# A change to a kernel

A Trainium2 kernel in raw Bass. Each change is traced through the code before it is run; then its result is given, and at the end why.

## The inputs

From the reference program:

~~~python
kernel_name = 'mk_hybrid_d1_jaxref_r4_6a0e86'
~~~

The reference program's inputs, by name, type and shape:

~~~text
L0_attn_a_x: float32 [4, 1024, 256]
L0_attn_a_w_qkv: float32 [768, 256]
L0_attn_a_w_gated: float32 [256, 256]
L0_attn_a_w_proj: float32 [256, 256]
L0_attn_a_gn_weight: float32 [256]
L0_attn_a_gn_bias: float32 [256]
L0_attn_b_time_maa_x: float32 [256]
L0_attn_b_time_maa_wkvrg: float32 [5, 256]
L0_attn_b_tm_w1: float32 [256, 160]
L0_attn_b_tm_w2: float32 [5, 32, 256]
L0_attn_b_time_decay: float32 [256]
L0_attn_b_td_w1: float32 [256, 64]
L0_attn_b_td_w2: float32 [64, 256]
L0_attn_b_time_faaaa: float32 [16, 16]
L0_attn_b_Wr: float32 [256, 256]
L0_attn_b_Wk: float32 [256, 256]
L0_attn_b_Wv: float32 [256, 256]
L0_attn_b_Wg: float32 [256, 256]
L0_attn_b_Wo: float32 [256, 256]
L0_attn_b_ln_w: float32 [256]
L0_attn_b_ln_b: float32 [256]
L0_ffn_Wg: float32 [8, 256]
L0_ffn_bg: float32 [8]
L0_ffn_w1: float32 [8, 512, 256]
L0_ffn_w2: float32 [8, 256, 256]
~~~

## The kernel

This version passes the check below. Parts that the changes do not touch are left out, as marked.

~~~python
from contextlib import ExitStack
import concourse.bass as bass
from concourse import mybir
ALU = mybir.AluOpType
ACT = mybir.ActivationFunctionType
F32 = mybir.dt.float32
BF16 = mybir.dt.bfloat16
AX = mybir.AxisListType.X
P = 128
C = 256
KT = C // P
B, T = 4, 1024
# ... lines 13 to 17 left out
BANK = 512
# ... lines 19 to 21 left out
def moments(dve, stats, scratch, mean, vare, step, first, n):
    even, odd = stats[:, :, 0:3], stats[:, :, 3:6]
    total, apart, squares = scratch[:, 0, :], scratch[:, 1, :], scratch[:, 2, :]
    dve.tensor_tensor(total, even[:, :, 1], odd[:, :, 1], ALU.add).then_inc(step, 1)
    dve.tensor_tensor(apart, even[:, :, 1], odd[:, :, 1], ALU.subtract).then_inc(step, 1)
    dve.tensor_tensor(squares, even[:, :, 2], odd[:, :, 2], ALU.add).then_inc(step, 1)
# ... lines 28 to 36 left out
def retention(nc, held, semaphores, d, x, x_loaded, x_stats, w_split, home):
    with ExitStack() as ctx:
# ... lines 39 to 184 left out
        with nc.Block() as block:
# ... lines 186 to 276 left out
            def _(act):
# ... lines 278 to 316 left out
                def normed(b, n):
# ... lines 318 to 320 left out
                    for k in range(KT):
                        act.activation(ynorm[:, k, n * HALF:(n + 1) * HALF], yt[:, b % 2, k, n * HALF:(n + 1) * HALF],
                                       ACT.Identity, bias=gn_shift[:, k:k + 1], scale=gn_scale[:, k:k + 1]) \
# ... lines 324 to 347 left out
            def _(pe):
# ... lines 349 to 386 left out
                def gate(i):
                    pe.wait_ge(v_ready, (i + 1) * 3)
                    for m in range(KT):
                        for k in range(KT):
                            mm = pe.matmul(ps_g[:, m * P:(m + 1) * P], w_gate[:, k, m * P:(m + 1) * P], xnt[:, i % 2, k, :],
                                           start=(k == 0), stop=(k == KT - 1))
                    mm.then_inc(gate_in_psum, 1)
# ... lines 394 to 464 left out
                for i in range(TILES):
# ... lines 466 to 482 left out
                    gate(i)
# ... lines 484 to 705 left out
def experts(nc, held, semaphores, used, d, x, ln_stats, w_split, name, xn_rows, y_rows, xs_loaded, ys_stored, home, weight, rec_loaded, first_rows, out=None):
    with ExitStack() as ctx:
# ... lines 708 to 861 left out
        with nc.Block() as block:
# ... lines 863 to 1119 left out
            def _(dve):
# ... lines 1121 to 1277 left out
                def gate(n, u):
                    dve.wait_ge(silu_ready, n + 1)
                    dve.tensor_tensor(act_in[:, u % 2, :], silu_g[:, u % 2, :], ps_h[:, u % 2, FF:2 * FF], ALU.mult) \
                        .then_inc(act_ready, 1)
# ... lines 1282 to 1292 left out
                def turn_of_loop(turn):
                    for n in range(turn * UNROLL, min((turn + 1) * UNROLL, NTILES)):
                        gate(n, n % UNROLL)
# ... lines 1296 to 1339 left out
TC = 512
CT = TC // P
CPB = T // TC
CHUNKS = B * CPB
def recurrence(nc, held, semaphores, used, d, x, x_stats, y_rows, home, weight, rec_loaded, first_rows, name="rec"):
    with ExitStack() as ctx:
# ... lines 1346 to 1364 left out
        ident, mean_m, same_head, earlier = const("ident"), const("head_mean"), const("same_head"), const("earlier")
# ... lines 1366 to 1372 left out
        eps = sb("eps", [P, 1])
# ... lines 1374 to 1411 left out
        square = sb("square", [P, KT, TC])
        hidden = square[:, 0, :]
        hidden_g = square[0:2 * LORA, 1, :]
        silu_g = sb("silu_g", [P, KT, TC])
        k_rows = silu_g[:].rearrange("p k t -> p (k t)").rearrange("p (i c) -> p i c", i=CT)
        core = ps("core", [P, 4, BANK])
        Y0, U0 = 2 * KT * SUB, 2 * KT * SUB + 2 * SUB
        even = ps("even", [P, KT, BANK])
        odd = ps("odd", [P, KT, BANK])
        even_columns = even[:].rearrange("p k t -> p (k t)")
# ... lines 1422 to 1441 left out
        mix_scaled = sem("mix_scaled")
# ... lines 1443 to 1479 left out
        var_in_psum = sem("var_in_psum")
        log_ready = sem("log_ready")
# ... lines 1482 to 1489 left out
        W_1, W_0, V_0, V_1, K_0, R_0, K_1, R_1, G_0, G_1 = range(1, 11)
        MIXES = 10
# ... lines 1492 to 1510 left out
        with nc.Block() as block:
            @block.sync
            def _(sp):
                for s in used:
                    sp.sem_clear(s)
                for c in range(1, CHUNKS):
# ... lines 1517 to 1521 left out
                sp.wait_ge(ys_loaded, (CHUNKS - 1) * 32)
# ... lines 1523 to 1526 left out
            def _(pool):
# ... lines 1528 to 1542 left out
                def add_token(c, position, tile, kt):
                    pool.wait_ge(mix_scaled, c * MIXES + position)
# ... lines 1545 to 1572 left out
                for n in range(-2, CHUNKS + 1):
                    now, ahead, behind = 0 <= n < CHUNKS, 0 <= n + 1 < CHUNKS, n >= 1
                    if behind:
                        sum_y(n - 1)
                    if now:
                        carry(n)
                    if ahead:
                        add_token(n + 1, W_1, mixed["w"], 1)
                        add_token(n + 1, W_0, mixed["w"], 0)
                        add_token(n + 1, V_0, mixed["v"], 0)
                        add_token(n + 1, V_1, mixed["v"], 1)
                    if now:
                        add_near_1(n)
                    if ahead:
                        add_token(n + 1, K_0, mixed["k"], 0)
                        add_token(n + 1, R_0, mixed["r"], 0)
                    if now:
                        add_near_23(n)
                    if ahead:
                        add_token(n + 1, K_1, mixed["k"], 1)
                        add_token(n + 1, R_1, mixed["r"], 1)
                        add_token(n + 1, G_0, mixed_g[(n + 1) % 2], 0)
                        add_token(n + 1, G_1, mixed_g[(n + 1) % 2], 1)
                    if n == -2:
                        rstd_of_first(0)
                        rstd_of_first(1)
                        pool.memset(eps[:], EPS).then_inc(zeroed, 1)
# ... lines 1600 to 1602 left out
                    elif n + 2 < CHUNKS:
                        rstd_of(n + 2)
            @block.scalar
            def _(act):
                def norm(c):
                    if c >= 1:
                        act.wait_ge(ln_rstd, 2 * c)
                    for i in range(CT):
                        if c == 0:
                            act.wait_ge(first_rstd, 2 * (2 * i // CT + 1))
                        act.activation(xn[:, i, :], x[:, c * CT + i, :], ACT.Identity, bias=offset[:, i:i + 1],
                                       scale=rstd[:, i:i + 1]).then_inc(xn_ready, 1)
                def tokens(c):
                    last = no_token[:] if c % CPB == 0 else xnt[:, :, TC:TC + 1]
                    if c > 0:
                        act.wait_ge(mix_ready, c * MIXES)
# ... lines 1619 to 1624 left out
                    act.activation(xnt[:, :, 1:TC + 1].rearrange("p k (i t) -> p i k t", i=2),
                                   even[:].rearrange("p i (k t) -> p i k t", k=KT), ACT.Copy).then_inc(xnt_ready, 1)
                def hidden_out(c):
                    act.wait_ge(hidden_in_psum, c + 1)
                    if c >= 2:
                        act.wait_ge(normed, (c - 1) * KT)
                    act.activation(hidden, odd[:, 0, :], ACT.Tanh).then_inc(hidden_ready, 1)
                    act.activation(hidden_g, odd[0:2 * LORA, 1, :], ACT.Tanh).then_inc(hidden_ready, 1)
                def hidden_d_out(c):
                    act.wait_ge(d_in_psum, c + 1)
                    act.activation(hidden_d[:], odd[:, 0, :], ACT.Tanh).then_inc(hidden_d_ready, 1)
                def decay_of(c):
                    act.wait_ge(decay_in_psum, c + 1)
                    if c > 0:
                        act.wait_ge(chain, (c - 1) * CHAIN + R2)
                    for kt in range(KT):
                        act.activation(w[1][:, kt, :], even[:, kt, :], ACT.Exp, bias=decay[:, kt:kt + 1]) \
                            .then_inc(decay_out, 1)
                    act.wait_ge(decay_out, (c + 1) * KT)
                    act.activation(w[1][:], w[1][:], ACT.Exp, scale=-1.0).then_inc(decay_ready, 1)
                def k_out(c):
                    act.wait_ge(k_in_psum, (c + 1) * KT)
                    act.activation(k[:], even[:], ACT.Copy).then_inc(k_ready, 1)
                def r_out(c):
                    act.wait_ge(r_in_psum, c + 1)
                    act.activation(r[:], even[:], ACT.Copy).then_inc(r_ready, 1)
                def v_out(c):
                    act.wait_ge(v_in_psum, c + 1)
                    act.activation(v[:].rearrange("p i c -> p (i c)"), odd_columns, ACT.Copy).then_inc(v_ready, 1)
                def v_heads_out(c):
                    act.wait_ge(v_ready, c * 2 + 1)
                    act.activation(own_columns(v_flat, 0, CT * NH),
                                   v[:].rearrange("p i (n two e) -> p (i n) two e", two=2, e=HD), ACT.Copy).then_inc(v_ready, 1)
                def vt_out(c):
                    act.wait_ge(vt_in_psum, c + 1)
                    act.activation(vt[:].rearrange("p k (h t) -> p (k h) t", h=2), core[:, :, 0:Y0], ACT.Copy).then_inc(vt_ready, 1)
                def silu(c, kt):
                    act.wait_ge(g_in_psum, c * KT + kt + 1)
                    act.wait_ge(u_in_psum, c + 1)
                    act.activation(silu_g[:, kt, :], odd[:, kt, :], ACT.Silu).then_inc(silu_ready, 1)
                def square_out(c):
                    act.wait_ge(y_summed, (c + 1) * KT)
                    if c >= 1:
                        act.wait_ge(normed, c * KT)
                    if c + 1 < CHUNKS:
# ... lines 1670 to 1679 stand in the diff
                def k8_rest(c):
                    act.wait_ge(chain, c * CHAIN + K4)
                    copy(c, blocks(k_8, 4)[:, :, 1, :], blocks(k, 4)[:, :, 1, :])
                def k12_rest(c):
                    copy(c, blocks(k_12, 8)[:, :, 1, 0:4], blocks(k, 8)[:, :, 1, 0:4])
                def k16_rest(c):
                    act.wait_ge(chain, c * CHAIN + K8)
                    act.wait_ge(k_copied, c * COPIES + K8_REST)
                    copy(c, blocks(k_16, 8)[:, :, 1, :], blocks(k_8, 8)[:, :, 1, :])
                sixteens_of_64 = k_16[:].rearrange("p k (b s i) -> p (k b) s i", s=4, i=16)
                def k32_rest(c):
                    act.wait_ge(chain, c * CHAIN + K16)
                    act.wait_ge(k_copied, c * COPIES + K16_REST)
                    copy(c, k_32[:].rearrange("p k b i -> p (k b) i")[:, :, 16:32], sixteens_of_64[:, :, 1, :])
                def k64_rest(c):
                    copy(c, k_64[:].rearrange("p k (b s i) -> p (k b) s i", s=4, i=16)[:, :, 3, :], sixteens_of_64[:, :, 3, :])
                def parted(into, source):
                    for e in range(HEADS):
                        act.activation(into(e), source, ACT.Copy, scale=one_of[:, e:e + 1]).then_inc(r_parted, 1)
                def r4_parted(c):
                    act.wait_ge(chain, c * CHAIN + R4)
                    parted(lambda e: r_4p[:, :, e, :, :], r[:].rearrange("p k (b i) -> p k b i", i=16)[:, :, :, 4:16])
                def r16_parted(c):
                    act.wait_ge(chain, c * CHAIN + R16)
                    parted(lambda e: r_16p[:, :, e, :, :], r[:].rearrange("p k (b two i) -> p k b two i", two=2, i=16)[:, :, :, 1, :])
                def r32_parted(c):
                    act.wait_ge(chain, c * CHAIN + R32)
                    parted(lambda e: r_32p[:, :, e, :, :], r[:].rearrange("p k (b two i) -> p k b two i", two=2, i=32)[:, :, :, 1, :])
                def mult_out(c):
                    act.wait_ge(chain, c * CHAIN + W64)
                    if c == 0:
                        act.wait_ge(zeroed, N_ZEROED)
                    else:
                        act.wait_ge(state_ready, c)
                    act.activation(s_mult[:, :, :, 1:SPC + 1], w[64][:].unsqueeze(2).to_broadcast([P, KT, PAIR, SPC]), ACT.Copy) \
                        .then_inc(s_mult_ready, 1)
                def k_rows_out(c):
                    act.wait_ge(k_rows_in_psum, c + 1)
                    if c >= 1:
                        act.wait_ge(gated, c * KT)
                    act.activation(k_rows.rearrange("p i c -> p (i c)"), even_columns, ACT.Copy).then_inc(k_rows_ready, 1)
                def y_raw(c, i):
                    act.wait_ge(y_in_psum, c * CT + i + 1)
                    if i < 2:
                        act.wait_ge(probs_ready, c * CT + i + 3)
                    if i == 0 and c > 0:
                        act.wait_ge(out_in_psum, c)
                    own = slice(Y0 + i % 2 * SUB, Y0 + i % 2 * SUB + SUB)
                    act.activation(y[:, :, i * P:(i + 1) * P].rearrange("p k (h t) -> p h k t", h=2),
# ... lines 1729 to 1738 stand in the diff
                        y_raw(n - 1, 3)
                    if now:
                        r_out(n)
                    if behind:
                        square_out(n - 1)
                        silu(n - 1, 0)
                        silu(n - 1, 1)
                        act.preload_act_table_set("natural_log_exp_and_others")
                    if ahead:
                        tokens(n + 1)
                    if now:
                        v_out(n)
                        k8_rest(n)
                    if behind:
                        if n == 1:
                            act.wait_ge(zeroed, N_ZEROED)
                        log(n - 1)
                    if now:
                        vt_out(n)
                    if behind:
                        root(n - 1)
                    if now:
                        r4_parted(n)
                    if ahead:
                        if n == -1:
                            act.wait_ge(rec_loaded, 32)
                        act.preload_act_table_set("exp_and_others")
                    if now:
                        k12_rest(n)
                    if ahead:
                        hidden_out(n + 1)
                    if now:
                        k16_rest(n)
                        r16_parted(n)
                        k32_rest(n)
                        r32_parted(n)
                        k64_rest(n)
                        k_rows_out(n)
                        v_heads_out(n)
                    if now:
                        mult_out(n)
                    if ahead:
                        hidden_d_out(n + 1)
                    if now:
                        y_raw(n, 0)
                    if ahead:
                        decay_of(n + 1)
                    if now:
# ... lines 1787 to 1789 left out
            def _(pe):
                def rows_of(g):
                    return slice(g * PAIR, (g + 1) * PAIR)
                def transpose_x(c):
# ... lines 1794 to 1796 left out
                    for i in range(CT):
                        if c == 0:
                            pe.wait_ge(xn_ready, i + 1)
                        for kt in range(KT):
                            mm = pe.transpose(even[:, i // 2, kt * C + i % 2 * P:kt * C + i % 2 * P + P],
                                              xn[:, i, kt * P:(kt + 1) * P], ident[:])
                    mm.then_inc(xt_in_psum, 1)
                def linear(bank, weights, source, columns):
                    for kt in range(KT):
                        mm = pe.matmul(bank, weights[:, kt, columns], source[:, kt, :], start=(kt == 0), stop=(kt == KT - 1))
                    return mm
                def hiddens(c):
                    if c == 0:
                        pe.wait_ge(xnt_ready, 1)
                        keep_going(odd[:, 1, :], 14)
                    pe.wait_ge(mixed_x_ready, (c + 1) * KT)
                    if c >= 1:
                        pe.wait_ge(v_ready, (c - 1) * 2 + 1)
                    linear(odd[:, 0, :], tm_w1, mixed["w"], slice(0, P))
                    linear(odd[0:2 * LORA, 1, :], tm_w1, mixed["w"], slice(P, P + 2 * LORA)).then_inc(hidden_in_psum, 1)
                def deltas(into, first, kt):
                    for f in (first, first + 1):
                        mm = pe.matmul(into[:, f - first, :], tm_w2[LORA * f:LORA * (f + 1), kt * P:(kt + 1) * P],
                                       hidden[LORA * f:LORA * (f + 1), :], start=True, stop=True)
                    mm.then_inc(delta_in_psum, 1)
                def deltas_wv_1(c):
                    if c >= 1:
                        pe.wait_ge(near_v, c * 4)
                    pe.wait_ge(hidden_ready, c * 2 + 2)
                    deltas(odd, 0, 1)
                def deltas_wv_0(c):
                    if c >= 2:
                        pe.wait_ge(x_added, c - 1)
                    elif c == 1:
                        pe.wait_ge(near_v, 2)
                    else:
                        pe.wait_ge(xnt_ready, 1)
                    deltas(even, 0, 0)
                def deltas_kr_0(c):
                    pe.wait_ge(mix_scaled, c * MIXES + V_1)
                    deltas(odd, 2, 0)
                def deltas_kr_1(c):
                    if c >= 1:
                        pe.wait_ge(k_rows_ready, c)
                    else:
                        pe.wait_ge(mix_scaled, V_0)
                    deltas(even, 2, 1)
                def deltas_g(c):
                    pe.wait_ge(hidden_d_ready, c + 1)
                    for kt in range(KT):
                        mm = pe.matmul(odd[:, kt, :], tm_w2_g[LORA * kt:LORA * (kt + 1), kt * P:(kt + 1) * P],
                                       hidden_g[LORA * kt:LORA * (kt + 1), :], start=True, stop=True)
# ... lines 1849 to 1860 stand in the diff
                def keys(c, m):
                    if m == 0:
                        pe.wait_ge(mix_ready, c * MIXES + K_1)
                        pe.wait_ge(decay_out, (c + 1) * KT)
                    linear(even[:, m, :], w_of["k"], mixed["k"], slice(m * P, (m + 1) * P)).then_inc(k_in_psum, 1)
                def receptances(c):
                    pe.wait_ge(mix_ready, c * MIXES + R_1)
                    pe.wait_ge(k_ready, c + 1)
                    for m in range(KT):
                        mm = linear(even[:, m, :], w_of["r"], mixed["r"], slice(m * P, (m + 1) * P))
                    mm.then_inc(r_in_psum, 1)
                def values(c):
                    pe.wait_ge(mix_ready, c * MIXES + V_1)
                    if c == 0:
                        pe.wait_ge(w_v_centred, 1)
                        pe.wait_ge(mix_scaled, G_1)
                    else:
                        pe.wait_ge(silu_ready, c * KT)
                    for i in range(CT):
                        for kt in range(KT):
                            mm = pe.matmul(odd[:, i // 2, i % 2 * C:(i % 2 + 1) * C], mixed["v"][:, kt, i * P:(i + 1) * P],
                                           w_of["v"][:, kt, :], start=(kt == 0), stop=(kt == KT - 1))
                    mm.then_inc(v_in_psum, 1)
                def transpose_v(c):
                    pe.wait_ge(v_ready, c * 2 + 1)
                    if c == 0:
                        pe.wait_ge(core_zeroed, 1)
                    else:
                        pe.wait_ge(y_out, c * CT)
                    for i in range(CT):
                        for kt in range(KT):
                            mm = pe.transpose(core[:, 2 * kt + i // 2, i % 2 * P:i % 2 * P + P], v[:, i, kt * P:(kt + 1) * P],
                                              ident[:])
                    mm.then_inc(vt_in_psum, 1)
                def gate(c, kt):
                    pe.wait_ge(mix_ready, c * MIXES + G_1)
                    if c + 1 < CHUNKS:
                        pe.wait_ge(mix_scaled, (c + 1) * MIXES + G_1)
                    else:
                        pe.wait_ge(near_v, c * 4 + 4)
# ... lines 1901 to 1911 stand in the diff
                    for kt in range(KT):
                        mm = pe.matmul(into[:, kt, 0:3 * FOURS], same_head[:], source[:, kt, :, :], start=True, stop=True)
                    mm.then_inc(near_in_psum, 1)
                def near_1_sum(c):
                    pe.wait_ge(chain, c * CHAIN + NEAR_1)
                    pe.wait_ge(near_v, c * 4 + 1)
                    near(c, even, near_1)
                def near_23_sum(c):
                    pe.wait_ge(chain, c * CHAIN + NEAR_3)
                    if c + 1 < CHUNKS:
                        pe.wait_ge(hidden_ready, (c + 2) * 2)
                    else:
                        pe.wait_ge(v_ready, c * 2 + 1)
                    near(c, odd, near_23)
                def scores_of(g, kt):
                    return core[:, KT * g + kt, 0:Y0].rearrange("p (e t) -> p e t", e=HEADS)
                def channels_of(g):
                    return slice(g * OWN, (g + 1) * OWN)
                def scores_by_4(c, i):
                    if i == 0:
                        pe.wait_ge(vt_ready, c + 1)
                    else:
                        pe.wait_ge(probs_ready, c * CT + i)
                    if i == 2:
                        pe.wait_ge(u_masked, (c + 1) * 2)
                    if i == 3:
                        pe.wait_ge(y_out, c * CT + 1)
                    pe.wait_ge(chain, c * CHAIN + K12)
                    pe.wait_ge(k_copied, c * COPIES + K12_REST)
                    pe.wait_ge(r_parted, c * PARTS + HEADS)
                    for kt in range(KT):
                        for n, keys_to in ((1, k), (2, k_8), (3, k_12)):
                            for h in range(2):
                                first = i * P + h * SUB
                                for g in range(P // OWN):
                                    into = scores_of(g, kt)[h * SUB:(h + 1) * SUB].rearrange("p e (b q j) -> p e b q j", q=4, j=4)
                                    pe.matmul(into[:, :, :, n, :], keys_to[channels_of(g), kt, first:first + SUB],
                                              r_4p[channels_of(g), kt, :, first // 16:first // 16 + 4, (n - 1) * 4:n * 4],
                                              start=True, stop=True)
                def scores_by_16(c, i):
                    pe.wait_ge(k_copied, c * COPIES + K16_REST)
                    pe.wait_ge(r_parted, c * PARTS + 2 * HEADS)
                    for kt in range(KT):
                        for h in range(2):
                            for half in range(2):
                                first = i * P + h * SUB + half * 32
                                rows = slice(h * SUB + half * 32, h * SUB + half * 32 + 16)
                                for g in range(P // OWN):
                                    pe.matmul(scores_of(g, kt)[rows, :, half * 32 + 16:half * 32 + 32],
                                              k_16[channels_of(g), kt, first:first + 16], r_16p[channels_of(g), kt, :, first // 32, :],
                                              start=True, stop=True)
                def scores_by_32(c, i):
                    pe.wait_ge(k_copied, c * COPIES + K32_REST)
                    pe.wait_ge(chain, c * CHAIN + K32)
                    pe.wait_ge(r_parted, c * PARTS + PARTS)
                    for kt in range(KT):
                        for h in range(2):
                            for g in range(P // OWN):
                                mm = pe.matmul(scores_of(g, kt)[h * SUB:h * SUB + 32, :, 32:64], k_32[channels_of(g), kt, 2 * i + h, :],
                                               r_32p[channels_of(g), kt, :, 2 * i + h, :], start=True, stop=True)
                    mm.then_inc(score_in_psum, 1)
# ... lines 1973 to 1983 stand in the diff
                    mm.then_inc(k_rows_in_psum, 1)
                def additions(c):
                    pe.wait_ge(k_rows_ready, c + 1)
                    pe.wait_ge(score_in_psum, c * CT + 2)
                    for i in range(CT):
                        for kt in range(KT):
                            for h in range(2):
                                rows = slice(h * SUB, (h + 1) * SUB)
                                for g in range(GROUPS):
                                    own = slice(kt * P + g * PAIR, kt * P + (g + 1) * PAIR)
                                    mm = pe.matmul(core[rows_of(g), KT * h + kt, U0 + i * PAIR:U0 + (i + 1) * PAIR],
                                                   k_rows[rows, i, own], v[rows, i, own], start=True, stop=True)
                    mm.then_inc(u_in_psum, 1)
                def outputs(c, i):
                    pe.wait_ge(state_ready, c + 1)
                    pe.wait_ge(chain, c * CHAIN + R64)
                    pe.wait_ge(v_ready, (c + 1) * 2)
                    if i < 2:
                        pe.wait_ge(score_in_psum, c * CT + i + 3)
                    else:
                        pe.wait_ge(probs_ready, c * CT + CT)
                        pe.wait_ge(y_out, c * CT + i)
                    own_y = slice(Y0 + i % 2 * SUB, Y0 + i % 2 * SUB + SUB)
                    for e in range(2):
                        for kt in range(KT):
                            for h in range(2):
                                rows = slice(h * SUB, (h + 1) * SUB)
                                for g in range(GROUPS):
                                    pe.matmul(core[rows_of(g), KT * h + kt, own_y],
                                              v_heads[rows, i, kt * HPT + 2 * g + e, :],
                                              probs[rows, i % 2, KT * (g // 2) + kt, g % 2 * 2 + e, :],
                                              start=(e == 0), stop=False)
                    for h in range(2):
                        for kt in range(KT):
                            for g in range(GROUPS):
                                mm = pe.matmul(core[rows_of(g), KT * h + kt, own_y], state[rows_of(g), kt, :, 2 * i + h],
                                               r[rows_of(g), kt, i * P + h * SUB:i * P + (h + 1) * SUB], start=False, stop=True)
                    mm.then_inc(y_in_psum, 1)
                def variance(c):
                    pe.wait_ge(square_ready, c + 1)
                    if c + 2 < CHUNKS:
                        pe.wait_ge(xnt_ready, c + 3)
                    elif c + 1 < CHUNKS:
                        pe.wait_ge(r_ready, CHUNKS)
# ... lines 2028 to 2035 stand in the diff
                        pe.wait_ge(y_rstd_ready, CHUNKS)
                        keep_going(odd[:, 0, :], 13)
                    pe.wait_ge(gated, (c + 1) * KT)
# ... lines 2039 to 2045 stand in the diff
                                           w_of["o"][:, kt, :], start=(kt == 0), stop=(kt == KT - 1))
                        if c + 1 == CHUNKS and i == CT // 2 - 1:
                            mm.then_inc(half_in_psum, 1)
                    mm.then_inc(out_in_psum, 1)
                def keep_going(into, times):
                    for _ in range(times):
                        pe.transpose(into[:, 0:P], ident[:], ident[:])
                pe.wait_ge(rec_loaded, 32)
                for n in range(-2, CHUNKS + 1):
                    now, ahead, behind = 0 <= n < CHUNKS, 0 <= n + 1 < CHUNKS, n >= 1
                    if now:
                        values(n)
                    if behind:
                        variance(n - 1)
                    if now:
                        transpose_v(n)
                        near_0(n)
                    if ahead:
                        hiddens(n + 1)
                    if now:
                        near_1_sum(n)
                        scores_by_4(n, 0)
                        near_23_sum(n)
                    if behind:
                        output(n - 1)
                    if now:
                        scores_by_16(n, 0)
                        scores_by_32(n, 0)
                    if ahead:
                        deltas_wv_1(n + 1)
                        deltas_wv_0(n + 1)
                    if now:
                        scores_by_4(n, 1)
                        scores_by_16(n, 1)
                        transpose_k(n)
                        scores_by_32(n, 1)
                    if ahead:
                        deltas_kr_0(n + 1)
                    if now:
                        additions(n)
                    if ahead:
                        hidden_decay(n + 1)
                    if now:
                        scores_by_4(n, 2)
                        scores_by_16(n, 2)
                        scores_by_32(n, 2)
                    if ahead:
                        deltas_kr_1(n + 1)
                    if now:
                        outputs(n, 0)
                    if ahead:
                        deltas_g(n + 1)
                        decays(n + 1)
                    if now:
# ... lines 2100 to 2118 stand in the diff
            @block.vector
            def _(dve):
                def step(op):
                    op.then_inc(chain, 1)
                def after(c, position):
                    dve.wait_ge(chain, c * CHAIN + position)
                def decay_product(c, n):
                    if n == 1:
                        dve.wait_ge(decay_ready, c + 1)
                    else:
                        after(c, {2: W2, 4: W4, 8: W8, 16: W16, 32: W32}[n])
                    if n == 32 and c >= 1:
                        dve.wait_ge(s_mult_ready, c)
                    pairs = products(n)
                    step(dve.tensor_tensor(w[2 * n][:].rearrange("p k b -> p (k b)"), pairs[:, :, 0], pairs[:, :, 1], ALU.mult))
                def near_products(c):
                    dve.wait_ge(r_ready, c + 1)
                    dve.wait_ge(k_ready, c + 1)
                    if c >= 1:
                        dve.wait_ge(y_summed, c * KT)
                        dve.wait_ge(near_added, c * 3)
                    for kt in range(KT):
                        step(dve.scalar_tensor_tensor(y_near[:, kt, :], r[:, kt, :], bonus[:, kt:kt + 1], k[:, kt, :],
                                                      ALU.mult, ALU.mult))
                    step(dve.tensor_tensor(near_1[:].rearrange("p k b i -> p (k b) i"), fours(r)[:, :, 1:4], fours(k)[:, :, 0:3],
                                           ALU.mult))
                def to_twos(c):
                    after(c, NEAR_1)
                    step(dve.tensor_tensor(blocks(k, 1)[:, :, 0, :], blocks(k, 1)[:, :, 0, :], of_blocks(products(1)[:, :, 1], 1),
                                           ALU.mult))
                    step(dve.tensor_tensor(blocks(r, 1)[:, :, 1, :], blocks(r, 1)[:, :, 1, :], of_blocks(products(1)[:, :, 0], 1),
                                           ALU.mult))
                    pairs = near_23[:].rearrange("p k b i -> p (k b) i")
                    after(c, K2)
                    step(dve.tensor_tensor(pairs[:, :, 0:1], fours(r)[:, :, 2:3], fours(k)[:, :, 0:1], ALU.mult))
                    after(c, R2)
                    step(dve.tensor_tensor(pairs[:, :, 1:3], fours(r)[:, :, 3:4].to_broadcast([P, KT * FOURS, 2]),
                                           fours(k)[:, :, 0:2], ALU.mult))
                def raise_r(c, n):
                    own = blocks(r, n)[:, :, 1, :]
                    step(dve.tensor_tensor(own, own, of_blocks(products(n)[:, :, 0], n), ALU.mult))
# ... lines 2160 to 2205 left out
                def times_v_0(c):
                    dve.wait_ge(vt_ready, c + 1)
                    dve.wait_ge(near_in_psum, c * 3 + 1)
                    dve.tensor_tensor(y_near[:], even[:], vt[:], ALU.mult).then_inc(near_v, 1)
                def times_v_1(c):
                    dve.wait_ge(near_in_psum, c * 3 + 2)
                    dve.tensor_tensor(near_1[:], even[:, :, 0:3 * FOURS].rearrange("p k (b i) -> p k b i", i=3),
# ... lines 2213 to 2221 left out
                def token_shift(c):
                    dve.wait_ge(xnt_ready, c + 1)
                    if c >= 1:
                        dve.wait_ge(mix_scaled, c * MIXES)
# ... lines 2226 to 2233 left out
                def mix(c, f, kt, bank):
                    i = maa_of[f]
                    tile = mixed_g[c % 2] if f == "g" else mixed[f]
                    dve.scalar_tensor_tensor(tile[:, kt, :], bank, maa[:, i, kt:kt + 1], sx[:, kt, :], ALU.add, ALU.mult) \
                        .then_inc(mix_scaled, 1)
                def mix_wv(c):
# ... lines 2240 to 2244 left out
                    mix(c, "w", 0, even[:, 0, :])
                    mix(c, "v", 0, even[:, 1, :])
                    mix(c, "v", 1, odd[:, 1, :])
                def mix_kr(c, kt):
# ... lines 2249 to 2251 left out
                    bank = (odd, even)[kt]
# ... lines 2253 to 2284 left out
                def norm_y(c):
                    dve.wait_ge(y_summed, (c + 1) * KT)
                    dve.wait_ge(y_rstd_ready, c + 1)
                    for kt in range(KT):
                        dve.scalar_tensor_tensor(y[:, kt, :], y[:, kt, :], ln_w[:, kt:kt + 1], square[:, kt, :], ALU.mult, ALU.mult) \
# ... lines 2290 to 2296 left out
                def last_out(c, h):
# ... lines 2298 to 2303 left out
                    dve.tensor_tensor(half, half, even[:, h, :], ALU.add).then_inc(x_added, 1)
# ... lines 2305 to 2315 left out
                def add_ys(c, part):
                    if part == 0:
                        dve.wait_ge(ys_loaded, c * 32)
                    tile = (xn, second_y)[part // 2]
                    for i in range(part % 2 * CT // 2, (part % 2 + 1) * CT // 2):
                        own = x[:, c * CT + i, :]
                        share = weight[:, part // 2, c * CT + i:c * CT + i + 1]
                        if part >= 2:
                            dve.wait_ge(ys_added, c * 2 * CT + i + 1)
                        dve.scalar_tensor_tensor(own, tile[:, i, :], share, own, ALU.mult, ALU.add).then_inc(ys_added, 1)
# ... lines 2326 to 2367 left out
                for n in range(-1, CHUNKS + 1):
                    now, ahead, behind = 0 <= n < CHUNKS, 0 <= n + 1 < CHUNKS, n >= 1
                    then = n + 2 < CHUNKS
                    if now:
# ... lines 2372 to 2375 left out
                    if ahead:
                        token_shift(n + 1)
                    if now:
                        to_fours(n)
                        if then:
                            add_ys(n + 2, 0)
                        k_to_eights(n)
                    if ahead:
                        mix_x(n + 1)
                    if n == -1:
                        add_ys(n + 2, 0)
                    if now:
                        k_to_twelves(n)
                        k_to_sixteens(n)
                        times_v_0(n)
                    if behind:
                        norm_y(n - 1)
                    if now:
                        r_to_eights(n)
                    if behind:
                        gate_y(n - 1)
                    if now:
                        r_to_sixteens(n)
                    if then:
                        add_ys(n + 2, 1)
                    if now:
                        times_v_1(n)
                        decay_product(n, 8)
                        decay_product(n, 16)
                        k_to_32(n)
                        r_to_32(n)
                        times_v_23(n)
                        k_to_64(n)
                    if n == CHUNKS:
                        last_out(n - 1, 0)
                        last_out(n - 1, 1)
                    elif behind:
                        add_out(n - 1)
                    if now:
                        mask(n, 0)
                    if ahead:
                        mix_wv(n + 1)
# ... lines 2418 to 2430 stand in the diff
                        mask(n, 2)
                    if ahead:
                        mix_g(n + 1)
                    if then:
                        add_ys(n + 2, 3)
                        stats_of_x(n + 2, 0)
                    if now:
                        mask(n, 3)
                    if then:
                        stats_of_x(n + 2, 1)
                    if ahead:
                        decay_product(n + 1, 1)
                    if then:
                        moments_of_x(n + 2)
                    if behind and n < CHUNKS:
                        stats_of_out(n - 1)
                dve.wait_ge(x_stats_ready, TILES)
def _shape_constants():
    import numpy as np
    f = np.float32
    half = np.arange(0, HD, 2, dtype=f)
    inv_freq = (f(1.0) / f(10000.0) ** (half / f(HD))).astype(f)
    t = np.arange(T, dtype=f)
    freqs = np.repeat((t[:, None] * inv_freq[None, :]).astype(f), 2, axis=1)
    scale_vec = (half + f(0.4 * HD)) / f(1.4 * HD)
    power = (t - T // 2) / f(512.0)
    scale = np.repeat(scale_vec[None, :].astype(np.float64) ** power[:, None], 2, axis=1)
    cos, sin = np.cos(freqs).astype(np.float64), np.sin(freqs).astype(np.float64)
    sin[:, 0::2] *= -1.0
    gamma = (f(1.0) - f(2.0) ** (f(-5.0) - np.arange(NH, dtype=f))).astype(np.float64)
    decay = gamma[None, :, None] ** np.arange(T, dtype=np.float64)[:, None, None]
    both = []
    for wave in (cos, sin):
        q = decay * (wave * scale)[:, None, :] * HD ** -0.5
        k = (wave / scale)[:, None, :] / decay
        table = np.concatenate([q.reshape(T, C), k.reshape(T, C)], axis=1)
        both.append(np.ascontiguousarray(table.reshape(TPB, P, 2 * C).transpose(1, 0, 2)).astype(f))
    i = np.arange(P)
    head = i // HD
    same = (head[:, None] == head[None, :]).astype(f)
    out = {
# ... lines 2472 to 2573 left out
~~~

## The check

Each version is built for the chip and then run in the instruction-level simulator with its race detector on. The run must end, and the outputs must be finite and agree with the reference within bounds. A version can fail by a data race, a semaphore race, a deadlock, NaN or inf, wrong values, a read of memory that it has not written, or a refusal by the build. The simulator fills memory that was never written with NaN and refuses most reads of bytes that still belong to an earlier tile.

## Change 1, to the kernel above

~~~diff
--- before.py
+++ after.py
@@ -1670,10 +1670,11 @@
                         act.wait_ge(delta_in_psum, (c + 2) * 5)
                     act.activation(square[:], y[:], ACT.Square).then_inc(square_ready, 1)
                 def log(c):
-                    act.wait_ge(var_in_psum, c + 1)
-                    act.activation(square[:], even[:], ACT.Ln, bias=eps[:]).then_inc(log_ready, 1)
+                    for kt in range(KT):
+                        act.wait_ge(var_in_psum, c * KT + kt + 1)
+                        act.activation(square[:, kt, :], even[:, kt, :], ACT.Ln, bias=eps[:]).then_inc(log_ready, 1)
                 def root(c):
-                    act.wait_ge(log_ready, c + 1)
+                    act.wait_ge(log_ready, (c + 1) * KT)
                     act.activation(square[:], square[:], ACT.Exp, scale=-0.5).then_inc(y_rstd_ready, 1)
                 def copy(c, into, source):
                     act.activation(into, source, ACT.Copy).then_inc(k_copied, 1)
@@ -1729,10 +1730,10 @@
                                    core[:, :, own].rearrange("p (h k) t -> p h k t", k=KT), ACT.Copy).then_inc(y_out, 1)
                 for n in range(-2, CHUNKS + 1):
                     now, ahead, behind = 0 <= n < CHUNKS, 0 <= n + 1 < CHUNKS, n >= 1
+                    if now:
+                        k_out(n)
                     if behind:
                         y_raw(n - 1, 2)
-                    if now:
-                        k_out(n)
                     if ahead:
                         norm(n + 1)
                     if behind:
@@ -1849,12 +1850,12 @@
                     mm.then_inc(delta_in_psum, 1)
                 def hidden_decay(c):
                     pe.wait_ge(mix_ready, c * MIXES + W_0)
-                    pe.wait_ge(mix_scaled, c * MIXES + R_0)
+                    pe.wait_ge(mix_scaled, c * MIXES + K_0)
                     linear(odd[:, 0, :], td_w1, mixed["w"], slice(0, P)).then_inc(d_in_psum, 1)
                 def decays(c):
                     pe.wait_ge(hidden_d_ready, c + 1)
-                    pe.wait_ge(mix_scaled, c * MIXES + R_1)
                     for kt in range(KT):
+                        pe.wait_ge(mix_scaled, c * MIXES + (K_1, R_1)[kt])
                         own = slice(kt * LORA_D, (kt + 1) * LORA_D)
                         mm = pe.matmul(even[:, kt, :], td_w2[own, kt * P:(kt + 1) * P], hidden_d[own, :], start=True, stop=True)
                     mm.then_inc(decay_in_psum, 1)
@@ -1901,11 +1902,11 @@
                     linear(odd[:, kt, :], w_of["g"], mixed_g[c % 2], slice(kt * P, (kt + 1) * P)).then_inc(g_in_psum, 1)
                 def near_0(c):
                     pe.wait_ge(chain, c * CHAIN + NEAR_0B)
-                    if c >= 1:
-                        pe.wait_ge(log_ready, c)
-                    else:
+                    if c == 0:
                         pe.wait_ge(xnt_ready, min(2, CHUNKS))
                     for kt in range(KT):
+                        if c >= 1:
+                            pe.wait_ge(log_ready, (c - 1) * KT + kt + 1)
                         mm = pe.matmul(even[:, kt, :], same_head[:], y_near[:, kt, :], start=True, stop=True)
                     mm.then_inc(near_in_psum, 1)
                 def near(c, into, source):
@@ -1973,11 +1974,11 @@
                 def transpose_k(c):
                     pe.wait_ge(chain, c * CHAIN + K64B)
                     pe.wait_ge(k_copied, c * COPIES + K64_REST)
-                    if c + 1 < CHUNKS:
-                        pe.wait_ge(mix_scaled, (c + 1) * MIXES + V_0)
-                    else:
+                    if c + 1 == CHUNKS:
                         pe.wait_ge(x_added, c)
                     for i in range(CT):
+                        if c + 1 < CHUNKS and i % 2 == 0:
+                            pe.wait_ge(mix_scaled, (c + 1) * MIXES + (W_0, V_0)[i // 2])
                         for kt in range(KT):
                             mm = pe.transpose(even[:, i // 2, i % 2 * C + kt * P:i % 2 * C + (kt + 1) * P],
                                               k_64[:, kt, i * P:(i + 1) * P], ident[:])
@@ -2028,8 +2029,7 @@
                     else:
                         pe.wait_ge(k_rows_ready, CHUNKS)
                     for kt in range(KT):
-                        mm = pe.matmul(even[:, kt, :], mean_m[:], square[:, kt, :], start=True, stop=True)
-                    mm.then_inc(var_in_psum, 1)
+                        pe.matmul(even[:, kt, :], mean_m[:], square[:, kt, :], start=True, stop=True).then_inc(var_in_psum, 1)
                 def output(c):
                     if c + 1 == CHUNKS:
                         pe.wait_ge(silu_ready, CHUNKS * KT)
@@ -2039,7 +2039,7 @@
                     if c + 1 < CHUNKS:
                         pe.wait_ge(near_v, (c + 1) * 4 + 2)
                     else:
-                        pe.wait_ge(log_ready, c + 1)
+                        pe.wait_ge(log_ready, (c + 1) * KT)
                     for i in range(CT):
                         for kt in range(KT):
                             mm = pe.matmul(even[:, i // 2, i % 2 * C:(i % 2 + 1) * C], y[:, kt, i * P:(i + 1) * P],
@@ -2100,19 +2100,19 @@
                         scores_by_4(n, 3)
                         scores_by_16(n, 3)
                         scores_by_32(n, 3)
+                    if ahead:
+                        keys(n + 1, 0)
+                    if now:
                         outputs(n, 1)
                     if ahead:
-                        keys(n + 1, 0)
+                        keys(n + 1, 1)
                     if now:
                         outputs(n, 2)
-                    if ahead:
-                        keys(n + 1, 1)
-                    if now:
+                        gate(n, 0)
                         outputs(n, 3)
                     if ahead:
                         receptances(n + 1)
                     if now:
-                        gate(n, 0)
                         gate(n, 1)
                     if n + 2 < CHUNKS:
                         transpose_x(n + 2)
@@ -2418,13 +2418,13 @@
                     if now:
                         decay_product(n, 32)
                         r_to_64(n)
+                    if then:
+                        add_ys(n + 2, 2)
                     if ahead:
                         mix_kr(n + 1, 0)
                     if now:
                         mask(n, 1)
                         states(n)
-                    if then:
-                        add_ys(n + 2, 2)
                     if ahead:
                         mix_kr(n + 1, 1)
                     if now:
~~~

### Trace

1. Hunks, in the diff's order:
- Act `log`: one Ln per kt over `even[:, kt]` into `square[:, kt]`. `var_in_psum` and `log_ready` now count 2 per chunk. `root` waits `(c+1)*KT`.
- Act loop: `k_out(n)` moves before `y_raw(n-1, 2)`.
- PE `hidden_decay`: waits K_0 instead of R_0 (`odd[:, 0]`).
- PE `decays`: waits K_1 for kt=0 and R_1 for kt=1 (`even`).
- PE `near_0`: per-kt `log_ready` wait.
- PE `transpose_k`: waits W_0 before i=0 and V_0 before i=2.
- PE `variance`: increments on each matmul.
- PE `output`: rescaled last `log_ready` wait.
- PE loop: `keys(n+1,0)` before `outputs(n,1)`, `keys(n+1,1)` before `outputs(n,2)`, `gate(n,0)` before `outputs(n,3)`.
- DVE: `add_ys(n+2, 2)` moves before `mix_kr(n+1, 0)`.

2. Counts of the split variance. `variance(0)` brings `var_in_psum` to 1, 2; `variance(3)` to 7, 8; `variance(7)` (CHUNKS = 8) to 15, 16. `log(c)` waits `c*2+kt+1`: 1, 2; 7, 8; 15, 16. `log_ready` follows the same series. `root(7)` waits 16, and the last `output` waits 16. `near_0(1)` waits 1 then 2, and `near_0(7)` waits 13 then 14, which are the two increments of `log(6)`. All printed users agree. No other user appears in the printed lines, and part of the DVE and pool bodies is left out.

3. Can `log` kt=0 overwrite `square` while PE reads it? It writes `square[:, 0, :]`, and the kt=1 matmul reads `square[:, 1, :]`. Matmuls complete in program order and the increment sits on the matmul itself, so count c*2+1 means that the matmul reading half 0 is finished. The two `even` halves are 512 fp32 each, one 2 KiB bank, so Act reading bank 0 beside PE writing bank 1 does not collide under the Trainium skill's page on PSUM. Half 1 is written only after its own count.

4. `near_0(c)` kt=0 writes `even[:, 0]` after `log(c-1)` kt=0 has read it; kt=1 does the same for bank 1. For c=0 the `xnt_ready` wait remains. `near_in_psum` is still incremented once, so `times_v_0` sees both banks complete. At n=1 Act waits `zeroed` before `log(0)`, so `eps` is written.

5. `hidden_decay`: does K_0 free `odd[:, 0]`? `deltas(odd, 2, 0)` puts f=2 at `odd[:, 0]` and f=3 at `odd[:, 1]`. The constants give K_0=5, R_0=6, and pool adds the token to `mixed["k"]` at K_0. So the fifth mix is k at kt 0. The body line of `mix_kr` naming `bank[:, 0]` is left out; the f order (w, v in `deltas(…, 0, …)` against `even[:, 0, :]`, `even[:, 1, :]`) is the printed analogue, and f=2 is k by the name `deltas_kr`. R_0 still reads bank 1 while PE writes bank 0. Its operand `mixed["w"]` is covered by the kept `mix_ready` W_0 wait, which follows W_1 as well.

6. `decays`: `deltas(even, 2, 1)` gives k in `even[:, 0]`, r in `even[:, 1]`. kt=0 waits K_1=7, kt=1 waits R_1=8; bank for bank. `decay_in_psum` is on the last matmul only.

7. `transpose_k`: i=0,1 write `even[:, 0]`, i=2,3 write `even[:, 1]`. `mix(c,"w",0,even[:, 0, :])` is W_0=2 and `mix(c,"v",0,even[:, 1, :])` is V_0=3. For n=0 the waits are 12 and 13, and for n=6 they are 72 and 73. At n=7 the old `x_added` 7 wait stays.

8. `keys(n+1,0)` before `outputs(n,1)`: is there a cycle? It needs `decay_out` (n+2)*2 and `mix_ready` K_1. Act reaches `decay_of(n+1)` after `y_raw(n,0)`, which needs `probs_ready` 4n+3, i.e. `mask(n,2)`. That mask needs the third scores and at most an earlier output; both precede on PE. K_1 comes from `mix_kr(n+1,1)`, before `mask(n,2)` on DVE, then from pool after `add_near_23(n)`. If `mask(n,3)` waits for `outputs(n,1)` (probs slot 1; its body is left out), none of the needed events lies behind it. `decays(n+1)` precedes on PE. No cycle appears.

9. Data of `keys`: `even[:, 0]` and `[:, 1]` were last read by the first Exp pair, covered by `decay_out` for both banks. `keys(n+1,1)` inherits that wait in PE order.

10. `k_out(n+1)` before `y_raw(n,2)`: Act needs `k_in_psum` 2(n+2), hence `keys(n+1,1)`, hence `outputs(n,1)`. That needs `score_in_psum` 4n+4, all issued earlier, and no later `y_out`. Next `outputs(n,2)` waits `y_out` 4n+2. The line that issues `y_raw(n,1)` is in the left-out end of the Act loop, where `y_raw(n,0)` and `decay_of(n+1)` stand before and `y_raw(n,2)` in the next trip. `outputs(n,3)` waits `y_out` 4n+3, from `y_raw(n,2)` after `k_out(n+1)`, whose matmuls precede it on PE. At n=-1 both keys run without outputs and `k_out(0)` follows.

11. Is `k` still being read when `k_out(n+1)` writes it? Readers: `scores_by_4(n, ·)` are earlier matmuls than `keys(n+1,1)`, so they are complete. The DVE chain is covered by `transpose_k`'s K64B wait and the R64 wait in `outputs(n,1)`. Act's own copies are covered by `k_copied` K64_REST. `additions` reads `k_rows`, `outputs` reads `r`. The dropped implication, that `outputs(n,2)` is done, protects no printed read of `k`.

12. `gate(n,0)` before `outputs(n,3)`: it writes `odd[:, 0]` after `mix_scaled` (n+1)*10+10, so the g deltas have been read. `mix_g(n+1)` stands before `mask(n,3)` on DVE and its deltas are earlier on PE. `hidden_d_out(n+1)` has read `odd[:, 0]`, since `decays` waited for it. At n=7 `near_v` 32 comes from `times_v_23`, before the masks. `silu(n,0)` still waits `u_in_psum` before it overwrites `k_rows`. `outputs` use `core`, so no bank is shared.

13. `r`: `receptances(n+1)` still follows `outputs(n,3)`, and `r_out` follows `r_in_psum`, so the state matmuls finish reading `r` first.

14. `add_ys(n+2,2)`: waits `ys_added` 8c+1 and 8c+2, supplied by part 0. Part 1 still precedes, raising 8c+4, then part 2 reaches 8c+6 and part 3 follows. At n=-1, c=1: waits 9, 10. Both are met. `ys_loaded` was waited for in part 0, and the move adds no new dependency.

15. Weighing: no count, bank or cycle fault is found. The riskiest new access is `k_out(n+1)` overwriting `k` earlier; it is closed by `keys(n+1,1)` coming after the K64B/K64_REST and R64 waits on PE. What remains open is an unseen `log_ready` or `var_in_psum` user in left-out lines. The forecast is that the version passes.

Verdict before the run: it passes the check (chance of passing: 88 in 100).

### Result

The version failed with a data race.

~~~text
PsumBankConflict: PSUM bank conflict (core 0): PE WRITE(rec_odd) and the earlier DVE READ(rec_odd) both use PSUM bank 7, partitions 0-31, and nothing orders them: the earlier instruction is DVE instruction #910 and engine PE is only synchronized with DVE instructions through #909.
Prior Instruction I-15839 : DVE TensorScalarPtr out=[dt.float32@rec_mixed_r_set:[[1024, 128], [1, 512]]] in=[dt.float32@rec_odd_set+512:[[1024, 128], [1, 512]], dt.float32@home_set+904:[[6520, 128], [1, 1]], dt.float32@rec_sx_set:[[1024, 128], [1, 512]]] op0=AluOpType.add reverse0=False op1=AluOpType.mult reverse1=False apply_transpose=False is_tensor_scalar_addr=False is_scalar_tensor_tensor=True is_tensor_tensor_scan=False negate_second_output=False  update:S[rec_mix_scaled]++1
Current Instruction I-10773 :  PE Matmult out=[dt.float32@rec_odd_set+512:[[1024, 128], [1, 512]]] in=[dt.float32@rec_square_set+33280:[[1024, 32], [1, 512]], dt.float32@home_set+209410:[[6520, 32], [1, 128]]] start_tensor_calc=True stop_tensor_calc=True tile_size=(32, 128) tile_position=(32, 0)  update:S[rec_delta_in_psum]++1
~~~

## Trying a fix

The earlier access is the DVE read of `odd[:, 1, :]` (`rec_odd_set+512`) that fills `mixed["r"]` at kt 0, the mix R_0. The PE instruction reads `square` at 33280 = 32 * 1024 + 512, partition 32 of `hidden_g`, so it is the kt = 1 matmul of `deltas_g`. That function waits only for `hidden_d_ready`. Before the change, `hidden_decay` waited R_0 earlier on PE and covered this write too; its line now waits K_0, and DVE #909, likely K_0, is the last one PE has seen. At n = -1 no score or output waits stand between. The repair must order R_0 before bank 1. A per-bank wait in `deltas_g` does so and keeps the early `hidden_decay`. Of the other waits the change relaxed, `decays` and `transpose_k` still reach their old count on their second bank.

~~~diff
--- before.py
+++ after.py
@@ -1846,4 +1846,5 @@
                     pe.wait_ge(hidden_d_ready, c + 1)
                     for kt in range(KT):
+                        pe.wait_ge(mix_scaled, c * MIXES + (K_0, R_0)[kt])
                         mm = pe.matmul(odd[:, kt, :], tm_w2_g[LORA * kt:LORA * (kt + 1), kt * P:(kt + 1) * P],
                                        hidden_g[LORA * kt:LORA * (kt + 1), :], start=True, stop=True)
~~~

PE now waits `mix_scaled` c * 10 + 6 before it writes `odd[:, 1, :]`, so the R_0 read is finished. No cycle arises: `mix_kr(n + 1, 0)` needs deltas that PE issued earlier, and the kernel before the change waited for the same count sooner. No count changes. The remaining risk is a second fault hidden behind this early one, in the moved keys or gate or in left-out mask lines. Chance of passing: 87 in 100.

The patched version passed the check.

The run confirms that ordering R_0 before the bank 1 write cures the fault; the patched version was not run on a chip. `hidden_decay` keeps its earlier start. The kt = 0 wait for K_0 adds no order, since `hidden_d_ready` already leads back to it. The forecast's "No cycle arises" rests partly on the left-out waits of `mix_kr`; the run met no deadlock. No run tested the other hunks one by one.

## Why change 1 failed

The deciding rule is in the Trainium skill's PSUM page: two engines on one bank and quadrant need ordering, and the hardware does not arbitrate. Before the change, PE's queue order carried the R_0 wait of `hidden_decay` forward to `deltas_g`. On a chip a late DVE read could collide, or read the g delta that has overwritten the r delta (not run).

The trace in hindsight. Step 5 went wrong by omission. It says "R_0 still reads bank 1 while PE writes bank 0", which is true of `hidden_decay` but not of what follows. It weighed the R_0 wait only for the instruction beneath it. Tracing `hidden_d_ready` back through `hidden_d_out` and `d_in_psum` would have ended at K_0. Running the PE loop at n=-1 would have shown only `deltas_kr_1(0)`, waiting V_0, between `hidden_decay(0)` and `deltas_g(0)`.

Step 12 looked at `odd` only for `gate`, and no step asked what orders the write by `deltas_g`. Step 15's "no count, bank or cycle fault is found" therefore missed a bank fault. The recounted semaphore values in steps 2, 6, 7 and 14 hold.

To carry over. When a wait on an in-order queue is weakened to what its own instruction needs, check that each later instruction on that queue that touches memory the old value freed is still ordered some other way. Do so on every loop trip, the first one included, where other waits may be absent.
